# A change to a kernel

A Trainium2 kernel in raw Bass. Each change is traced through the code before it is run; then its result is given, and at the end why.

## The inputs

From the reference program:

~~~python
kernel_name = 'mk_adj_resnorm_d1_adj_r2_9b4b28'
_drawn_inputs = setup_inputs
def setup_inputs(seed: int=0):
    np.random.seed(seed)
    _w = jnp.asarray
    def _rec_inputs():
        import jax
        import jax.numpy as jnp
        _gk = jax.random.key(seed)
        x = -0.0005207 + 1.001 * jax.random.normal(jax.random.fold_in(_gk, 1), (4096, 128), jnp.float32)
        _a = jax.random.bernoulli(jax.random.fold_in(_gk, 2), 0.000976562, (4096, 4096))
        _a = jnp.logical_or(_a, jnp.eye(4096, dtype=bool))
        _af = _a.astype(jnp.float32)
        _af = _af * jax.random.uniform(jax.random.fold_in(_gk, 3), (4096, 4096), jnp.float32, 0.05, 1)
        adj = _af
        return (x, adj)
    x, adj = _rec_inputs()
    def _L0_gnn_setup():
        import jax, jax.numpy as jnp
        import numpy as np
        N, IN_DIM, HID = (4096, 128, 128)
        def _gcn_layer(x, adj, W, b):
            d_inv_sqrt = (jnp.sum(adj, axis=1) + 1e-09) ** (-0.5)
            msg = d_inv_sqrt[:, None] * adj * d_inv_sqrt[None, :] @ x
            return jax.nn.relu(msg @ W + b)
        key = jax.random.key(seed)
        ks = jax.random.split(key, 9)
        feature_x = jax.random.normal(ks[0], (N, IN_DIM), dtype=jnp.float32)
        spatial_x = jax.random.normal(ks[1], (N, IN_DIM), dtype=jnp.float32)
        adj = jax.random.uniform(ks[2], (N, N), dtype=jnp.float32)
        s_in = 1.0 / np.sqrt(IN_DIM)
        s_hid = 1.0 / np.sqrt(2 * HID)
        W_f = jax.random.uniform(ks[3], (IN_DIM, HID), dtype=jnp.float32, minval=-s_in, maxval=s_in)
        b_f = jax.random.uniform(ks[4], (HID,), dtype=jnp.float32, minval=-s_in, maxval=s_in)
        W_s = jax.random.uniform(ks[5], (IN_DIM, HID), dtype=jnp.float32, minval=-s_in, maxval=s_in)
        b_s = jax.random.uniform(ks[6], (HID,), dtype=jnp.float32, minval=-s_in, maxval=s_in)
        W_att = jax.random.uniform(ks[7], (2 * HID, 1), dtype=jnp.float32, minval=-s_hid, maxval=s_hid)
        b_att = jax.random.uniform(ks[8], (1,), dtype=jnp.float32, minval=-s_hid, maxval=s_hid)
        return {'feature_x': feature_x, 'spatial_x': spatial_x, 'adj': adj, 'W_f': W_f, 'b_f': b_f, 'W_s': W_s, 'b_s': b_s, 'W_att': W_att, 'b_att': b_att}
    _L0_gnn_all = _L0_gnn_setup()
    _L0_gnn_in = {k: v for k, v in _L0_gnn_all.items() if k in ('spatial_x', 'W_f', 'b_f', 'W_s', 'b_s', 'W_att', 'b_att')}
    del _L0_gnn_all
    return {'x': x, 'adj': adj, 'L0_gnn_spatial_x': _L0_gnn_in['spatial_x'], 'L0_gnn_W_f': _L0_gnn_in['W_f'], 'L0_gnn_b_f': _L0_gnn_in['b_f'], 'L0_gnn_W_s': _L0_gnn_in['W_s'], 'L0_gnn_b_s': _L0_gnn_in['b_s'], 'L0_gnn_W_att': _L0_gnn_in['W_att'], 'L0_gnn_b_att': _L0_gnn_in['b_att']}
def setup_inputs(seed=0):
    import zlib
    import numpy as np
    out = dict(_drawn_inputs(seed))
    spreads = {}
    factors = {'L0_gnn_b_f': 3.271, 'L0_gnn_b_s': 2.998, 'L0_gnn_W_att': 5.685}
    for name, (base, spread) in spreads.items():
        noise = np.random.default_rng([zlib.crc32(name.encode()), seed]).standard_normal(out[name].shape)
        drawn = base * np.exp(spread * noise) if base else spread * noise
        out[name] = jnp.asarray(drawn.astype(out[name].dtype))
    for name, factor in factors.items():
        out[name] = (out[name] * factor).astype(out[name].dtype)
    return out
~~~

## The kernel

This version passes the check below.

~~~python
from contextlib import ExitStack
import concourse.bass as bass
from concourse import mybir
ALU = mybir.AluOpType
ACT = mybir.ActivationFunctionType
AX = mybir.AxisListType
F32 = mybir.dt.float32
F32R = mybir.dt.float32r
P = 128
IB = 512
GT = 4
RAWS = 3
SPLITS = 3
NATS = 3
YRING = 8
ROWS = 12
HALVED = 10
WARM = 10
def plan(T):
    G = T // GT
    FRONT = T - 2 * GT
    runs, items = [], []
    def add_runs(gs, tiles, pairs):
        new = [len(runs) + i for i in range(len(gs))]
        runs.extend((g, tiles, pair, (0, IB)) for g, pair in zip(gs, pairs))
        return new
    def column(new, tiles):
        blocks = [(e, t) for e in new for t in tiles]
        items.extend(blocks[i:i + 4] for i in range(0, len(blocks), 4))
    def spread(new, tiles):
        items.extend([(e, t) for e in new] for t in tiles)
    sets = [[0, 1, 2, 3], [4, 6, 5, 7]]
    for n, tiles in enumerate([[0], [0, 1], [1, 2], [2, 3], [3, 4, 5]]):
        spread(add_runs(sets[n % 2], tiles, range(4)), tiles)
    for n in range(3, FRONT // 2):
        old, fresh = [2 * n - 2, 2 * n - 1], [2 * n, 2 * n + 1]
        new = add_runs(sets[n % 2], old + fresh, range(4))
        column(new, old)
        spread(new, fresh)
    tiles = [FRONT - 2, FRONT - 1]
    column(add_runs(sets[0], tiles, [0, 1, 2, 0]), tiles)
    first = len(runs)
    s6, s7 = list(range(FRONT, FRONT + GT)), list(range(FRONT + GT, T))
    runs.extend((g, s6 + s7, (g + 1) % 3, (0, IB)) for g in range(G - 1))
    runs.append((G - 1, s6 + s7, 2, (0, IB // 2)))
    runs.append((G - 1, s6 + s7, 0, (IB // 2, IB)))
    order = [(0, s6), (1, s6), (0, s7), (1, s7)] + [(g, s) for g in range(2, G - 1) for s in (s6, s7)]
    order += [(G - 1, s6 + s7), (G, s6 + s7)]
    items.extend([(first + g, t) for t in s] for g, s in order)
    return runs, items
def build(nc, At, adj, xs_in, W_f, W_s, b_f, b_s, W_att, b_att, out):
    N = adj.shape[0]
    F = W_f.shape[0]
    H = W_f.shape[1]
    H2 = 2 * H
    T = N // P
    G = T // GT
    assert F == P and H == P and T % GT == 0 and G == 8
    runs, items = plan(T)
    K = len(items)
    FINAL = K - 2 * G
    FIRST_LAST = len(runs) - G - 1
    BLK = GT * IB
    assert K == T * G // GT
    def sweeps(k):
        order, i = [], 0
        while i < len(items[k]):
            n = i
            while n < len(items[k]) and items[k][n][0] == items[k][i][0]:
                n += 1
            order += [(j, half) for half in range(2) for j in range(i, n)]
            i = n
        return order
    done_no, last_signal, end_item = {}, {}, {}
    for k in range(K):
        for j, half in sweeps(k):
            e, t = items[k][j]
            if t == runs[e][1][-1]:
                done_no[e, half] = len(done_no) + 1
                last_signal[k] = ("half", len(done_no))
                end_item[e] = k
        j, half = sweeps(k)[-1]
        e, t = items[k][j]
        if t != runs[e][1][-1]:
            last_signal[k] = ("early", 1 + sum(s == "early" for s, n in last_signal.values()))
    evac_order = sorted(range(len(runs)), key=lambda e: done_no[e, 0])
    evac_no = {e: i for i, e in enumerate(evac_order)}
    ends = [end_item[FIRST_LAST + g] for g in range(G - 1)]
    def same_pair_before(e):
        return max((evac_no[d] for d in range(e) if runs[d][2] == runs[e][2]), default=None)
    def same_group_before(e):
        return max((evac_no[d] for d in range(e) if runs[d][0] == runs[e][0]), default=None)
    BY_COLUMN = [G - 2, G - 1]
    FULL = (G - 2) * GT
    SUMMED = range(GT, 5 * GT)
    parts = {k: [] for k in range(K)}
    parts[0], parts[2] = [0, 1], [2, 3]
    parts[4], parts[6], parts[8], parts[9] = [4, 5], [6, 7], [8, 9], [10, 11]
    for n in range(12, 30):
        parts[n - 2].append(n)
    for n in range(30, 2 * FULL + 2 * GT):
        parts[28 + (n - 30) * 4 // 5].append(n)
    def tile_of(n):
        return n // 2 if n < 2 * FULL else FULL + n - 2 * FULL
    def last_part(r):
        return 2 * r + 1 if r < FULL else 2 * FULL + r - FULL
    def summed_blocks(k):
        return [j for j, (e, t) in enumerate(items[k])
                if k < FINAL and t in SUMMED and runs[e][0] in BY_COLUMN]
    def blocks_summed(k):
        return sum(len(summed_blocks(i)) for i in range(k + 1))
    SHARES = [(0, 0, N // 4), (1, 0, N // 8), (1, N // 4, N // 8)]
    COLLECT = FINAL - 6
    last_use = {t: max(k for k in range(K) if t in [b[1] for b in items[k]]) for t in range(T)}
    def y_position(r):
        whole = next(k for k in range(K) if last_part(r if r < FULL else r // GT * GT + GT - 1) in parts[k])
        free = last_use[r - YRING] + SPLITS if r >= YRING else 0
        return max(whole, free) if r < FULL else max(whole, free, COLLECT + 4)
    y_at = {k: [] for k in range(K)}
    for r in range(T):
        y_at[y_position(r)].append(r)
    X_AFTER = {y_position(m * GT) - (2 if m == 1 else 4): m for m in range(1, G)}
    assert len(X_AFTER) == G - 1
    H_F, H_S, H_ALL = slice(0, H), slice(H, H2), slice(0, H2)
    DIF = slice(H2, H2 + F)
    L_MIX, L_JOIN, L_SQUARE, L_NORM = 4, 5, 6, 7
    TAIL = G - 1
    LAST = (G - 1) * GT
    HALVES = [range(LAST, LAST + 2), range(LAST + 2, T)]
    OWN_MIX = [LAST - 2, LAST - 1, T - 2]
    BY_VECTOR = [T - 2, *HALVES[0], T - 1]
    POOL_MIX = [r for r in range(T) if r not in OWN_MIX]
    ZRING = 2 * GT
    def group_at(k, lag):
        return next((g for g in range(TAIL) if FINAL + (ends[g] - FINAL) + lag == k), None)
    At_v = At.rearrange("(k p c) -> k p c", p=P, c=BLK)
    adj_v = adj.rearrange("(r p) (h c) -> r h p c", p=P, h=2)
    adj_r = adj.rearrange("(r p) c -> r p c", p=P)
    xs_v = xs_in.rearrange("(m p t f) -> m p t f", p=P, t=GT, f=H2)
    out_v = out.rearrange("(r p) f -> r p f", p=P)
    bf_v = b_f.rearrange("(a h) -> a h", a=1).to_broadcast([P, H])
    bs_v = b_s.rearrange("(a h) -> a h", a=1).to_broadcast([P, H])
    watt_v = W_att.rearrange("h a -> a h").to_broadcast([P, H2])
    batt_v = b_att.rearrange("(a h) -> a h", a=1).to_broadcast([P, 1])
    with ExitStack() as ctx:
        def sb(name, shape, dt=F32):
            return ctx.enter_context(nc.sbuf_tensor(name, shape, dt))
        def ps(name, shape, dt=F32):
            return ctx.enter_context(nc.psum_tensor(name, shape, dt))
        def sem(name):
            return ctx.enter_context(nc.semaphore(name))
        raw = sb("raw", [P, RAWS, BLK])
        nat = sb("nat", [P, NATS, N // 2])
        Ah = sb("Ah", [P, SPLITS, BLK], F32R)
        Al = sb("Al", [P, SPLITS, BLK], F32R)
        acc = sb("acc", [P, G, 2, IB])
        Yh = sb("Yh", [P, YRING, H2], F32R)
        Yl = sb("Yl", [P, YRING, H2], F32R)
        xs = sb("xs", [P, T, H2])
        rs = sb("rs", [P, T, 2])
        rs0 = sb("rs0", [P, 2, 5])
        S = sb("S", [P, len(BY_COLUMN), IB])
        ones = sb("ones", [P, 1])
        dg = sb("dg", [P, T])
        D = sb("D", [P, T])
        mhalf = sb("mhalf", [P, GT])
        epsc = sb("epsc", [P, GT])
        Wfs = sb("Wfs", [P, H2])
        bias = sb("bias", [P, H2])
        watt = sb("watt", [P, H2])
        batt = sb("batt", [P, 1])
        fin = sb("fin", [P, ROWS, H2 + F])
        lg = sb("lg", [P, T])
        att = sb("att", [P, T])
        st6 = sb("st6", [P, 6])
        mv = sb("mv", [P, T, 2])
        vare = sb("vare", [P, T])
        rstd = sb("rstd", [P, T])
        shift = sb("shift", [P, T])
        less = sb("less", [P, T])
        ysum = sb("ysum", [P, T])
        ysq = sb("ysq", [P, T])
        dsum = sb("dsum", [P, T - FULL])
        share = sb("share", [P, GT])
        zero = sb("zero", [P, GT])
        tiny = sb("tiny", [P, GT])
        sums = ps("sums", [P, 4, 2, IB])
        raw_in = [sem(f"raw_in{i}") for i in range(RAWS)]
        raw0_in = [sem("raw0_first"), sem("raw0_second")]
        nat1_first = sem("nat1_first")
        nat_in = [sem(f"nat_in{i}") for i in range(NATS)]
        x_early = [sem("x_first"), sem("x_second")]
        xs_sem = [sem(f"xs_in{i}") for i in range(G)]
        const_in = sem("const_in")
        pool_const = sem("pool_const")
        rs_act = sem("rs_act")
        rs_dve = sem("rs_dve")
        part_ok = sem("part_ok")
        block_sum_ok = sem("block_sum_ok")
        collected = sem("collected")
        column_ok = sem("column_ok")
        dg_ok = sem("dg_ok")
        D_ok = sem("D_ok")
        Yh_ok = sem("Yh_ok")
        Yl_ok = sem("Yl_ok")
        high_ok = sem("high_ok")
        low_ok = sem("low_ok")
        early_done = sem("early_done")
        half_done = sem("half_done")
        evac_ok = sem("evac_ok")
        w_ok = sem("w_ok")
        z_ok = sem("z_ok")
        relu_ok = sem("relu_ok")
        dif_ok = sem("dif_ok")
        res_ok = sem("res_ok")
        own_dif_ok = sem("own_dif_ok")
        own_res_ok = sem("own_res_ok")
        logit_ok = sem("logit_ok")
        ysq_ok = sem("ysq_ok")
        dsum_ok = sem("dsum_ok")
        gate_ok = sem("gate_ok")
        y_ok = sem("y_ok")
        stats_ok = sem("stats_ok")
        aggr_ok = sem("aggr_ok")
        vare_ok = sem("vare_ok")
        last_vare_ok = sem("last_vare_ok")
        last_rstd_ok = sem("last_rstd_ok")
        last_norm_ok = sem("last_norm_ok")
        rstd_ok = sem("rstd_ok")
        less_ok = sem("less_ok")
        shift_ok = sem("shift_ok")
        norm_ok = sem("norm_ok")
        stored = sem("stored")
        block = ctx.enter_context(nc.Block())
        def item_done(eng, k):
            which, n = last_signal[k]
            eng.wait_ge(half_done if which == "half" else early_done, n)
        def raw_here(eng, k, block=0):
            if k == 0:
                eng.wait_ge(raw0_in[block // 2], 16)
            else:
                eng.wait_ge(raw_in[k % RAWS], 16 * (k // RAWS + (0 if k % RAWS == 0 else 1)))
        def pieces(k):
            if k == 0:
                return [(i, i + 1) for i in range(GT)]
            return [(0, 2), (2, GT)] if k < HALVED else [(0, GT)]
        def z_of(r):
            return nat[:, 0, (r % ZRING) * H2:(r % ZRING + 1) * H2]
        def w_sums(r):
            q = r % GT
            bank, c = (q // 2, q % 2) if r < LAST else (q % 2, q // 2)
            return bank, c * H2
        def nat_here(eng, n):
            pieces_in = sum(2 if m >= 2 * FULL else 1 for m in range(n % NATS, n + 1, NATS))
            eng.wait_ge(nat_in[n % NATS], 16 * pieces_in)
        def share_here(eng, i):
            eng.wait_ge(nat1_first if i == 1 else nat_in[SHARES[i][0]], 16)
        def part_summed(eng, n):
            eng.wait_ge(rs_act, n + 1 if n < 1 else n + 2)
            if n < 2:
                eng.wait_ge(rs_dve, (1, 3)[n])
        @block.sync
        def _(sp):
            def load_item(k):
                if k >= RAWS:
                    sp.wait_ge(low_ok, GT * (k - RAWS + 1))
                    if summed_blocks(k - RAWS):
                        sp.wait_ge(block_sum_ok, blocks_summed(k - RAWS))
                if k == 0:
                    sp.dma_start(raw[:, 0, 0:2 * IB], At_v[0, :, 0:2 * IB]).then_inc(raw0_in[0], 16)
                    sp.dma_start(raw[:, 0, 2 * IB:BLK], At_v[0, :, 2 * IB:BLK]).then_inc(raw0_in[1], 16)
                else:
                    sp.dma_start(raw[:, k % RAWS, :], At_v[k]).then_inc(raw_in[k % RAWS], 16)
            def load_part(n):
                r = tile_of(n)
                if n >= NATS:
                    part_summed(sp, n - NATS)
                if n == 1:
                    sp.dma_start(nat[:, 1, 0:N // 4], adj_v[0, 1, :, 0:N // 4]).then_inc(nat1_first, 16)
                    sp.dma_start(nat[:, 1, N // 4:N // 2], adj_v[0, 1, :, N // 4:N // 2]).then_inc(nat_in[1], 16)
                elif r < FULL:
                    sp.dma_start(nat[:, n % NATS, :], adj_v[r, n % 2]).then_inc(nat_in[n % NATS], 16)
                else:
                    a, b = SUMMED[0] * P, (SUMMED[-1] + 1) * P
                    sp.dma_start(nat[:, n % NATS, 0:a], adj_r[r, :, 0:a]).then_inc(nat_in[n % NATS], 16)
                    sp.dma_start(nat[:, n % NATS, a:a + N - b], adj_r[r, :, b:N]).then_inc(nat_in[n % NATS], 16)
            def load_x(m):
                sp.dma_start(xs[:, m * GT:(m + 1) * GT, :], xs_v[m]).then_inc(xs_sem[m], 16)
            sp.dma_start(xs[:, 0:1, :], xs_v[0, :, 0:1, :]).then_inc(x_early[0], 16)
            for k in range(K):
                for n in parts[k]:
                    load_part(n)
                if k == 2:
                    sp.dma_start(xs[:, 1:2, :], xs_v[0, :, 1:2, :]).then_inc(x_early[1], 16)
                if k == 4:
                    sp.dma_start(xs[:, 2:GT, :], xs_v[0, :, 2:GT, :]).then_inc(xs_sem[0], 16)
                load_item(k)
                if k in X_AFTER:
                    load_x(X_AFTER[k])
                if k == FINAL + 1:
                    sp.dma_start(Wfs[:, 0:H], W_f).then_inc(const_in, 16)
                    sp.dma_start(Wfs[:, H:H2], W_s).then_inc(const_in, 16)
                    sp.dma_start(bias[:, 0:H], bf_v).then_inc(const_in, 16)
                    sp.dma_start(bias[:, H:H2], bs_v).then_inc(const_in, 16)
                    sp.dma_start(watt[:, :], watt_v).then_inc(const_in, 16)
                    sp.dma_start(batt[:, :], batt_v).then_inc(const_in, 16)
            for r in [*range(LAST), *BY_VECTOR]:
                if r < LAST:
                    sp.wait_ge(norm_ok, r + 1)
                else:
                    sp.wait_ge(last_norm_ok, BY_VECTOR.index(r) + 1)
                sp.dma_start(out_v[r], xs[:, r, 0:F]).then_inc(stored, 16)
            sp.wait_ge(stored, 16 * T)
        @block.tensor
        def _(pe):
            def block_of(k, j, half):
                e, t = items[k][j]
                g, tiles, pair, (a, b) = runs[e]
                first, last = t == tiles[0], t == tiles[-1]
                to = sums[:, pair, half, 0:b - a]
                hs = slice(half * H, (half + 1) * H)
                cols = slice(j * (b - a), (j + 1) * (b - a))
                high, low = Ah[:, k % SPLITS, cols], Al[:, k % SPLITS, cols]
                pe.matmul(to, Yh[:, t % YRING, hs], high, start=first, stop=False)
                pe.matmul(to, Yl[:, t % YRING, hs], high, start=False, stop=False)
                mm = pe.matmul(to, Yh[:, t % YRING, hs], low, start=False, stop=last)
                if last:
                    mm.then_inc(half_done, 1)
                return mm
            def weigh_tile(r, half):
                bank, c = w_sums(r)
                q = r % GT
                return pe.matmul(sums[:, 3, bank, c + half * H:c + (half + 1) * H],
                                 acc[:, r // GT, half, q * P:(q + 1) * P],
                                 Wfs[:, half * H:(half + 1) * H], start=True, stop=True)
            def weigh(g):
                pe.wait_ge(evac_ok, 2 * (evac_no[FIRST_LAST + g] + 1))
                if g == 0:
                    pe.wait_ge(const_in, 16 * 6)
                else:
                    pe.wait_ge(z_ok, GT * g)
                for r in range(g * GT, (g + 1) * GT):
                    weigh_tile(r, 0)
                    weigh_tile(r, 1).then_inc(w_ok, 1)
            def weigh_half(rows):
                part = HALVES.index(rows)
                evacuated = 2 * evac_no[FIRST_LAST + TAIL + part]
                pe.wait_ge(z_ok, rows[0])
                pe.wait_ge(evac_ok, evacuated + 1)
                for r in rows:
                    weigh_tile(r, 0)
                pe.wait_ge(evac_ok, evacuated + 2)
                for r in rows:
                    weigh_tile(r, 1).then_inc(w_ok, 1)
            def collect():
                pe.wait_ge(block_sum_ok, blocks_summed(FINAL))
                pe.wait_ge(evac_ok, 2 * (max(evac_no[e] for e in range(FIRST_LAST)
                                             if runs[e][2] == 3 and end_item[e] < COLLECT) + 1))
                for i in range(len(BY_COLUMN)):
                    for q in range(GT):
                        c = i * GT + q
                        mm = pe.matmul(sums[:, 3, 0, c:c + 1], S[:, i, q * P:(q + 1) * P], ones[:, :],
                                       start=True, stop=True)
                mm.then_inc(collected, 1)
            pe.wait_ge(pool_const, 7)
            pe.wait_ge(rs_dve, 1)
            for i in range(WARM):
                pe.matmul(sums[:, 3, 1, 0:P], S[:, 0, 0:P], S[:, 0, 0:P], start=True, stop=True)
            started = set()
            y_seen = low_seen = 0
            for k in range(K):
                due = group_at(k, 1)
                for step, (j, half) in enumerate(sweeps(k)):
                    if due == TAIL - 1 and step == len(items[k]):
                        weigh(due)
                    if k == K - 1 and step == GT:
                        weigh_half(HALVES[0])
                    e, t = items[k][j]
                    if t + 1 > y_seen:
                        y_seen = t + 1
                        pe.wait_ge(Yl_ok, y_seen)
                    split = GT * k + next(b for a, b in pieces(k) if j < b) if len(items[k]) == GT else GT * (k + 1)
                    if split > low_seen:
                        low_seen = split
                        pe.wait_ge(low_ok, low_seen)
                    if e not in started:
                        started.add(e)
                        if same_pair_before(e) is not None:
                            pe.wait_ge(evac_ok, 2 * (same_pair_before(e) + 1))
                        if k == COLLECT + 1 and runs[e][2] == 3:
                            pe.wait_ge(column_ok, 1)
                    mm = block_of(k, j, half)
                if last_signal[k][0] == "early":
                    mm.then_inc(early_done, 1)
                if due is not None and due < TAIL - 1:
                    weigh(due)
                if k == COLLECT:
                    collect()
            weigh_half(HALVES[1])
        @block.vector
        def _(dve):
            def low(k, a, b):
                if k >= SPLITS:
                    item_done(dve, k - SPLITS)
                raw_here(dve, k, a)
                dve.wait_ge(high_ok, GT * k + b)
                dve.tensor_tensor(Al[:, k % SPLITS, a * IB:b * IB], raw[:, k % RAWS, a * IB:b * IB],
                                  Ah[:, k % SPLITS, a * IB:b * IB],
                                  ALU.subtract).then_inc(low_ok, b - a)
            def y_low(r):
                dve.wait_ge(Yh_ok, r + 1)
                dve.wait_ge(D_ok, r + 1)
                if r >= YRING:
                    item_done(dve, last_use[r - YRING])
                dve.scalar_tensor_tensor(out=Yl[:, r % YRING, :], in0=xs[:, r, :], scalar=D[:, r:r + 1],
                                         in1=Yh[:, r % YRING, :].bitcast(F32), op0=ALU.mult,
                                         op1=ALU.subtract).then_inc(Yl_ok, 1)
            def evacuate_half(e, half):
                g, tiles, pair, (a, b) = runs[e]
                dve.wait_ge(half_done, done_no[e, half])
                if same_group_before(e) is None:
                    dve.tensor_copy(acc[:, g, half, :], sums[:, pair, half, :]).then_inc(evac_ok, 1)
                else:
                    dve.wait_ge(evac_ok, 2 * same_group_before(e) + half + 1)
                    dve.tensor_tensor(acc[:, g, half, a:b], sums[:, pair, half, 0:b - a], acc[:, g, half, a:b],
                                      ALU.add).then_inc(evac_ok, 1)
            def evacuate(e):
                evacuate_half(e, 0)
                evacuate_half(e, 1)
            def affine(r):
                bank, c = w_sums(r)
                dve.wait_ge(w_ok, 2 * (r // 2 + 1) if r < LAST else r + 1)
                if r == 0:
                    dve.wait_ge(const_in, 16 * 6)
                if r >= ZRING:
                    dve.wait_ge(relu_ok, r - ZRING + 1)
                dve.scalar_tensor_tensor(out=z_of(r), in0=sums[:, 3, bank, c:c + H2],
                                         scalar=D[:, r:r + 1], in1=bias[:, :], op0=ALU.mult,
                                         op1=ALU.add).then_inc(z_ok, 1)
            def logit(r):
                dve.wait_ge(z_ok, r + 1)
                if r >= ZRING:
                    dve.wait_ge(logit_ok, r - ZRING + 1)
                c = (r % ZRING) * H2
                dve.scalar_tensor_tensor(out=nat[:, 1, c:c + H2], in0=z_of(r), scalar=0.0,
                                         in1=watt[:, :], op0=ALU.max, op1=ALU.mult,
                                         accum_out=lg[:, r:r + 1]).then_inc(logit_ok, 1)
            def mix(r):
                f = fin[:, r % ROWS, :]
                dve.wait_ge(relu_ok, r + 1)
                dve.tensor_tensor(f[:, DIF], f[:, H_F], f[:, H_S], ALU.subtract).then_inc(own_dif_ok, 1)
                dve.tensor_tensor(xs[:, r, 0:F], xs[:, r, 0:F], f[:, H_S], ALU.add).then_inc(own_res_ok, 1)
            def mixed(r):
                if r in OWN_MIX:
                    dve.wait_ge(own_dif_ok, OWN_MIX.index(r) + 1)
                    dve.wait_ge(own_res_ok, OWN_MIX.index(r) + 1)
                else:
                    dve.wait_ge(dif_ok, POOL_MIX.index(r) + 1)
                    dve.wait_ge(res_ok, POOL_MIX.index(r) + 1)
            def join(r):
                dve.wait_ge(gate_ok, r + 1)
                mixed(r)
                dve.scalar_tensor_tensor(out=xs[:, r, 0:F], in0=fin[:, r % ROWS, DIF], scalar=att[:, r:r + 1],
                                         in1=xs[:, r, 0:F], op0=ALU.mult, op1=ALU.add,
                                         accum_out=ysum[:, r:r + 1]).then_inc(y_ok, 1)
            def join_last(r):
                n = r - (T - 2)
                dve.wait_ge(gate_ok, r + 1)
                mixed(r)
                dve.scalar_tensor_tensor(out=xs[:, r, 0:F], in0=fin[:, r % ROWS, DIF], scalar=att[:, r:r + 1],
                                         in1=xs[:, r, 0:F], op0=ALU.mult, op1=ALU.add).then_inc(y_ok, 1)
                dve.wait_ge(y_ok, r + 1)
                if n >= 1:
                    dve.wait_ge(aggr_ok, n)
                dve.bn_stats(st6[:, :], xs[:, r, 0:F]).then_inc(stats_ok, 1)
                dve.wait_ge(stats_ok, n + 1)
                dve.bn_aggr(mv[:, r, :], st6[:, :]).then_inc(aggr_ok, 1)
                dve.wait_ge(aggr_ok, n + 1)
                dve.tensor_tensor(vare[:, r:r + 1], mv[:, r, 1:2], epsc[:, 0:1], ALU.add).then_inc(last_vare_ok, 1)
            def normalise_last(r):
                if r in HALVES[0]:
                    dve.wait_ge(rstd_ok, HALVES[0][-1] + 1)
                    dve.wait_ge(less_ok, HALVES[0][-1] + 1)
                    dve.tensor_scalar(xs[:, r, 0:F], xs[:, r, 0:F], less[:, r:r + 1], rstd[:, r:r + 1],
                                      ALU.add, ALU.mult).then_inc(last_norm_ok, 1)
                else:
                    dve.wait_ge(last_rstd_ok, r - (T - 2) + 1)
                    dve.tensor_scalar(xs[:, r, 0:F], xs[:, r, 0:F], mv[:, r, 0:1], rstd[:, r:r + 1],
                                      ALU.subtract, ALU.mult).then_inc(last_norm_ok, 1)
            def of_group(g):
                return range(g * GT, (g + 1) * GT)
            def column_sums():
                dve.wait_ge(collected, 1)
                dve.tensor_copy(rs[:, FULL:T, 1], sums[:, 3, 0, 0:T - FULL]).then_inc(column_ok, 1)
            def own_share(i):
                n, c, width = SHARES[i]
                share_here(dve, i)
                dve.tensor_reduce(rs0[:, 1, i:i + 1], nat[:, n, c + width:c + 2 * width], AX.X,
                                  ALU.add).then_inc(rs_dve, 1)
            for i in range(3):
                own_share(i)
            evacuated = set()
            def evacuate_new(runs_ended):
                for e in runs_ended:
                    if e not in evacuated:
                        evacuated.add(e)
                        evacuate(e)
            for k in range(K):
                ended = [e for e in evac_order if end_item[e] == k - 2]
                ending = [e for e in evac_order if end_item[e] == k - 1]
                if k < HALVED:
                    evacuate_new(ending[:2])
                else:
                    if len(ended) == GT:
                        evacuate_new(ended[:3])
                    if len(ending) == GT:
                        evacuate_new(ending[:1])
                for a, b in pieces(k):
                    low(k, a, b)
                    if a == 0:
                        if k >= HALVED and len(ending) == GT:
                            evacuate_new(ending[:2])
                        for r in y_at[k]:
                            y_low(r)
                        if k < HALVED:
                            evacuate_new(ending[:3])
                if k < HALVED:
                    evacuate_new(ending)
                if k == COLLECT + 2:
                    column_sums()
                g = group_at(k, L_JOIN)
                if g is not None:
                    for r in of_group(g):
                        join(r)
                g = group_at(k, L_MIX)
                if g is not None:
                    for r in of_group(g):
                        affine(r)
                    for r in of_group(g):
                        logit(r)
                if k < K - 1:
                    evacuate_new(ended)
            evacuate(FIRST_LAST + TAIL - 1)
            for r in of_group(TAIL - 2):
                join(r)
            evacuate_half(FIRST_LAST + TAIL, 0)
            for r in of_group(TAIL - 1):
                affine(r)
            for r in of_group(TAIL - 1):
                logit(r)
            evacuate_half(FIRST_LAST + TAIL, 1)
            mix(LAST - 2)
            mix(LAST - 1)
            join(LAST - 2)
            join(LAST - 1)
            join(LAST - 4)
            for r in HALVES[0]:
                affine(r)
            join(LAST - 3)
            for r in HALVES[0]:
                logit(r)
            evacuate_half(FIRST_LAST + TAIL + 1, 0)
            evacuate_half(FIRST_LAST + TAIL + 1, 1)
            for r in HALVES[0]:
                join(r)
            for r in HALVES[1]:
                affine(r)
                logit(r)
            mix(T - 2)
            join_last(T - 2)
            join_last(T - 1)
            for r in BY_VECTOR:
                normalise_last(r)
        @block.scalar
        def _(act):
            def high(k):
                if k >= SPLITS:
                    item_done(act, k - SPLITS)
                for a, b in pieces(k):
                    raw_here(act, k, a)
                    act.activation(Ah[:, k % SPLITS, a * IB:b * IB], raw[:, k % RAWS, a * IB:b * IB],
                                   ACT.Copy).then_inc(high_ok, b - a)
                    if a == 0:
                        for r in y_at[k]:
                            y_high(r)
            def row_sum(n):
                r = tile_of(n)
                nat_here(act, n)
                h = n % 2 if r < FULL else 0
                act.activation(nat[:, n % NATS, :], nat[:, n % NATS, :], ACT.Copy,
                               accum_out=rs[:, r, h:h + 1]).then_inc(rs_act, 1)
            def own_share(i):
                n, c, width = SHARES[i]
                share_here(act, i)
                act.activation(nat[:, n, c:c + width], nat[:, n, c:c + width], ACT.Copy,
                               accum_out=rs0[:, 0, i:i + 1]).then_inc(rs_act, 1)
            def y_high(r):
                act.wait_ge(D_ok, r + 1)
                if r < 2:
                    act.wait_ge(x_early[r], 16)
                else:
                    act.wait_ge(xs_sem[r // GT], 16)
                if r >= YRING:
                    item_done(act, last_use[r - YRING])
                act.activation(Yh[:, r % YRING, :], xs[:, r, :], ACT.Copy,
                               scale=D[:, r:r + 1]).then_inc(Yh_ok, 1)
            def relu(r):
                act.wait_ge(z_ok, r + 1)
                if r >= ROWS:
                    act.wait_ge(y_ok, r - ROWS + 1)
                act.activation(fin[:, r % ROWS, H_ALL], z_of(r), ACT.Relu).then_inc(relu_ok, 1)
            def gate(rows):
                a, b = rows[0], rows[-1] + 1
                act.wait_ge(logit_ok, b)
                act.activation(att[:, a:b], lg[:, a:b], ACT.Sigmoid, bias=batt[:, :]).then_inc(gate_ok, b - a)
            def square(r):
                act.wait_ge(less_ok, r + 1)
                act.activation(fin[:, r % ROWS, H_F], xs[:, r, 0:F], ACT.Square, bias=less[:, r:r + 1],
                               accum_out=ysq[:, r:r + 1]).then_inc(ysq_ok, 1)
            def normalise(r):
                act.wait_ge(shift_ok, r + 1)
                act.activation(xs[:, r, 0:F], xs[:, r, 0:F], ACT.Identity,
                               bias=shift[:, r:r + 1], scale=rstd[:, r:r + 1]).then_inc(norm_ok, 1)
            def of_group(g):
                return range(g * GT, (g + 1) * GT)
            for i in range(3):
                own_share(i)
            for k in range(K):
                for n in parts[k]:
                    if n >= 2:
                        row_sum(n)
                high(k)
                if k == FINAL + 4:
                    act.wait_ge(const_in, 16 * 6)
                g = group_at(k, L_JOIN)
                if g is not None:
                    gate(of_group(g))
                g = group_at(k, L_NORM)
                if g is not None:
                    for r in of_group(g):
                        normalise(r)
                g = group_at(k, L_SQUARE)
                if g is not None:
                    for r in of_group(g):
                        square(r)
                g = group_at(k, L_MIX)
                if g is not None:
                    for r in of_group(g):
                        relu(r)
            gate(of_group(TAIL - 2))
            for r in of_group(TAIL - 3):
                normalise(r)
            for r in of_group(TAIL - 2):
                square(r)
            for r in of_group(TAIL - 1):
                relu(r)
            gate(of_group(TAIL - 1))
            for r in of_group(TAIL - 2):
                normalise(r)
            for r in HALVES[0]:
                relu(r)
            square(LAST - 4)
            square(LAST - 3)
            gate(HALVES[0])
            square(LAST - 2)
            square(LAST - 1)
            for r in HALVES[1]:
                relu(r)
                gate([r])
            for r in HALVES[0]:
                square(r)
            for r in of_group(TAIL - 1):
                normalise(r)
        @block.gpsimd
        def _(pool):
            def degree(r):
                part_summed(pool, last_part(r))
                pool.tensor_scalar(dg[:, r:r + 1], rs[:, r, 0:1], rs[:, r, 1:2], 1e-9,
                                   ALU.add, ALU.add).then_inc(dg_ok, 1)
                pool.wait_ge(dg_ok, r + 1)
                pool.tensor_tensor(D[:, r:r + 1], dg[:, r:r + 1], mhalf[:, 0:1], ALU.pow).then_inc(D_ok, 1)
            def first_degree():
                for i in range(3):
                    pool.wait_ge(rs_act, i + 1)
                    pool.wait_ge(rs_dve, i + 1)
                    if i == 0:
                        pool.tensor_scalar(rs0[:, 0, 3:4], rs0[:, 0, 0:1], rs0[:, 1, 0:1], 1e-9,
                                           ALU.add, ALU.add).then_inc(part_ok, 1)
                    elif i == 1:
                        pool.wait_ge(part_ok, 1)
                        pool.tensor_scalar(rs0[:, 0, 4:5], rs0[:, 0, 1:2], rs0[:, 1, 1:2], rs0[:, 0, 3:4],
                                           ALU.add, ALU.add).then_inc(part_ok, 1)
                    else:
                        pool.wait_ge(part_ok, 2)
                        pool.tensor_scalar(dg[:, 0:1], rs0[:, 0, 2:3], rs0[:, 1, 2:3], rs0[:, 0, 4:5],
                                           ALU.add, ALU.add).then_inc(dg_ok, 1)
                pool.wait_ge(dg_ok, 1)
                pool.tensor_tensor(D[:, 0:1], dg[:, 0:1], mhalf[:, 0:1], ALU.pow).then_inc(D_ok, 1)
            def last_degrees(rows):
                a, b = rows[0], rows[-1] + 1
                part_summed(pool, last_part(b - 1))
                pool.wait_ge(column_ok, 1)
                pool.tensor_tensor(dsum[:, a - FULL:b - FULL], rs[:, a:b, 0], rs[:, a:b, 1],
                                   ALU.add).then_inc(dsum_ok, b - a)
                pool.wait_ge(dsum_ok, b - FULL)
                pool.tensor_tensor(dg[:, a:b], dsum[:, a - FULL:b - FULL], tiny[:, 0:b - a],
                                   ALU.add).then_inc(dg_ok, b - a)
                pool.wait_ge(dg_ok, b)
                pool.tensor_tensor(D[:, a:b], dg[:, a:b], mhalf[:, 0:b - a], ALU.pow).then_inc(D_ok, b - a)
            def sum_block(k, j):
                g = runs[items[k][j][0]][0] - BY_COLUMN[0]
                n = blocks_summed(k - 1) + summed_blocks(k).index(j)
                raw_here(pool, k)
                if n >= 1:
                    pool.wait_ge(block_sum_ok, n)
                pool.tensor_tensor(S[:, g, :], S[:, g, :], raw[:, k % RAWS, j * IB:(j + 1) * IB],
                                   ALU.add).then_inc(block_sum_ok, 1)
            def mix(r):
                f = fin[:, r % ROWS, :]
                pool.wait_ge(relu_ok, r + 1)
                pool.tensor_tensor(f[:, DIF], f[:, H_F], f[:, H_S], ALU.subtract).then_inc(dif_ok, 1)
                pool.tensor_tensor(xs[:, r, 0:F], xs[:, r, 0:F], f[:, H_S], ALU.add).then_inc(res_ok, 1)
            def mean(rows):
                a, b = rows[0], rows[-1] + 1
                pool.wait_ge(y_ok, b)
                pool.tensor_tensor(less[:, a:b], ysum[:, a:b], share[:, 0:b - a], ALU.mult).then_inc(less_ok, b - a)
            def deviation(rows):
                a, b = rows[0], rows[-1] + 1
                pool.wait_ge(ysq_ok, b)
                pool.tensor_scalar(vare[:, a:b], ysq[:, a:b], 1.0 / F, 1e-5, ALU.mult,
                                   ALU.add).then_inc(vare_ok, b - a)
                pool.wait_ge(vare_ok, b)
                pool.tensor_tensor(rstd[:, a:b], vare[:, a:b], mhalf[:, 0:b - a], ALU.pow).then_inc(rstd_ok, b - a)
                if a >= LAST:
                    return
                pool.wait_ge(rstd_ok, b)
                pool.wait_ge(less_ok, b)
                pool.tensor_tensor(shift[:, a:b], less[:, a:b], rstd[:, a:b], ALU.mult).then_inc(shift_ok, b - a)
            def last_deviation(rows):
                a, b = rows[0], rows[-1] + 1
                pool.wait_ge(last_vare_ok, b - (T - 2))
                pool.tensor_tensor(rstd[:, a:b], vare[:, a:b], mhalf[:, 0:b - a],
                                   ALU.pow).then_inc(last_rstd_ok, b - a)
            pool.memset(mhalf[:, :], -0.5).then_inc(pool_const, 1)
            pool.memset(epsc[:, :], 1e-5).then_inc(pool_const, 1)
            pool.memset(zero[:, :], 0.0).then_inc(pool_const, 1)
            pool.memset(S[:, :, :], 0.0).then_inc(pool_const, 1)
            pool.memset(ones[:, :], 1.0).then_inc(pool_const, 1)
            pool.memset(tiny[:, :], 1e-9).then_inc(pool_const, 1)
            pool.memset(share[:, :], -1.0 / F).then_inc(pool_const, 1)
            pool.wait_ge(pool_const, 7)
            first_degree()
            for k in range(2, FINAL):
                for r in range(1, FULL):
                    if last_part(r) in parts[k]:
                        degree(r)
                for j in summed_blocks(k):
                    sum_block(k, j)
            last_degrees(range(FULL, FULL + GT))
            last_degrees(range(FULL + GT, T))
            def of_group(g):
                return range(g * GT, (g + 1) * GT)
            for g in range(TAIL):
                if g >= 1:
                    mean(of_group(g - 1))
                    deviation(of_group(g - 1))
                for r in of_group(g):
                    if r not in OWN_MIX:
                        mix(r)
            mix(HALVES[0][0])
            mean(of_group(TAIL - 1))
            mix(HALVES[0][1])
            mean(HALVES[0])
            deviation(of_group(TAIL - 1))
            mix(T - 1)
            last_deviation([T - 2])
            deviation(HALVES[0])
            last_deviation([T - 1])
def kernel(**inputs):
    import numpy as np
    import concourse.bacc as bacc
    from concourse.bass_utils import run_bass_kernel_spmd
    nc = bacc.Bacc("TRN2", target_bir_lowering=False, num_devices=1)
    adj = np.ascontiguousarray(inputs["adj"])
    T = adj.shape[0] // P
    runs, items = plan(T)
    At = np.empty((len(items), P, GT * IB), adj.dtype)
    for k, blocks in enumerate(items):
        for j, (e, t) in enumerate(blocks):
            g, tiles, pair, (a, b) = runs[e]
            At[k, :, j * (b - a):(j + 1) * (b - a)] = adj[g * IB + a:g * IB + b, t * P:(t + 1) * P].T
    both = np.concatenate([inputs["x"], inputs["L0_gnn_spatial_x"]], axis=1)
    both = both.reshape(T // GT, GT, P, -1).transpose(0, 2, 1, 3)
    arrays = {"in_At": At.reshape(-1), "in_adj": adj, "in_xs": np.ascontiguousarray(both).reshape(-1)}
    for name in ["W_f", "W_s", "b_f", "b_s", "W_att", "b_att"]:
        arrays[f"in_{name}"] = np.ascontiguousarray(inputs[f"L0_gnn_{name}"])
    args = [nc.dram_tensor(name, a.shape, F32, kind="ExternalInput").ap() for name, a in arrays.items()]
    args.append(nc.dram_tensor("out", inputs["x"].shape, F32, kind="ExternalOutput").ap())
    build(nc, *args)
    return run_bass_kernel_spmd(nc, [arrays], core_ids=[0]).results[0]["out"]
~~~

## The check

Each version is built for the chip and then run in the instruction-level simulator with its race detector on. The run must end, and the outputs must be finite and agree with the reference within bounds. A version can fail by a data race, a semaphore race, a deadlock, NaN or inf, wrong values, a read of memory that it has not written, or a refusal by the build. The simulator fills memory that was never written with NaN and refuses most reads of bytes that still belong to an earlier tile.

## Change 1, to the kernel above

~~~diff
--- before.py
+++ after.py
@@ -44,7 +44,8 @@
     runs.extend((g, s6 + s7, (g + 1) % 3, (0, IB)) for g in range(G - 1))
     runs.append((G - 1, s6 + s7, 2, (0, IB // 2)))
     runs.append((G - 1, s6 + s7, 0, (IB // 2, IB)))
-    order = [(0, s6), (1, s6), (0, s7), (1, s7)] + [(g, s) for g in range(2, G - 1) for s in (s6, s7)]
+    order = [(0, s6), (1, s6), (2, s6), (0, s7), (1, s7), (3, s6), (2, s7), (3, s7)]
+    order += [(g, s) for g in range(4, G - 1) for s in (s6, s7)]
     order += [(G - 1, s6 + s7), (G, s6 + s7)]
     items.extend([(first + g, t) for t in s] for g, s in order)
     return runs, items
@@ -92,14 +93,18 @@
         return max((evac_no[d] for d in range(e) if runs[d][0] == runs[e][0]), default=None)
     BY_COLUMN = [G - 2, G - 1]
     FULL = (G - 2) * GT
-    SUMMED = range(GT, 5 * GT)
+    SUMMED = range(0, FULL)
+    PLAIN = [(a, b) for a, b in ((0, SUMMED[0] * P), ((SUMMED[-1] + 1) * P, N)) if a < b]
+    PLAIN_COLS = sum(b - a for a, b in PLAIN)
     parts = {k: [] for k in range(K)}
     parts[0], parts[2] = [0, 1], [2, 3]
     parts[4], parts[6], parts[8], parts[9] = [4, 5], [6, 7], [8, 9], [10, 11]
     for n in range(12, 30):
         parts[n - 2].append(n)
-    for n in range(30, 2 * FULL + 2 * GT):
-        parts[28 + (n - 30) * 4 // 5].append(n)
+    for n in range(30, 2 * FULL):
+        parts[n - 3].append(n)
+    for i in range(2 * GT):
+        parts[FINAL - 3 + i // 2].append(2 * FULL + i)
     def tile_of(n):
         return n // 2 if n < 2 * FULL else FULL + n - 2 * FULL
     def last_part(r):
@@ -110,12 +115,12 @@
     def blocks_summed(k):
         return sum(len(summed_blocks(i)) for i in range(k + 1))
     SHARES = [(0, 0, N // 4), (1, 0, N // 8), (1, N // 4, N // 8)]
-    COLLECT = FINAL - 6
+    COLLECT = FINAL - 2
     last_use = {t: max(k for k in range(K) if t in [b[1] for b in items[k]]) for t in range(T)}
     def y_position(r):
         whole = next(k for k in range(K) if last_part(r if r < FULL else r // GT * GT + GT - 1) in parts[k])
         free = last_use[r - YRING] + SPLITS if r >= YRING else 0
-        return max(whole, free) if r < FULL else max(whole, free, COLLECT + 4)
+        return max(whole, free) if r < FULL else max(whole, free, COLLECT + 2 + (r - FULL) // GT)
     y_at = {k: [] for k in range(K)}
     for r in range(T):
         y_at[y_position(r)].append(r)
@@ -251,7 +256,7 @@
             bank, c = (q // 2, q % 2) if r < LAST else (q % 2, q // 2)
             return bank, c * H2
         def nat_here(eng, n):
-            pieces_in = sum(2 if m >= 2 * FULL else 1 for m in range(n % NATS, n + 1, NATS))
+            pieces_in = sum(len(PLAIN) if m >= 2 * FULL else 1 for m in range(n % NATS, n + 1, NATS))
             eng.wait_ge(nat_in[n % NATS], 16 * pieces_in)
         def share_here(eng, i):
             eng.wait_ge(nat1_first if i == 1 else nat_in[SHARES[i][0]], 16)
@@ -281,9 +286,10 @@
                 elif r < FULL:
                     sp.dma_start(nat[:, n % NATS, :], adj_v[r, n % 2]).then_inc(nat_in[n % NATS], 16)
                 else:
-                    a, b = SUMMED[0] * P, (SUMMED[-1] + 1) * P
-                    sp.dma_start(nat[:, n % NATS, 0:a], adj_r[r, :, 0:a]).then_inc(nat_in[n % NATS], 16)
-                    sp.dma_start(nat[:, n % NATS, a:a + N - b], adj_r[r, :, b:N]).then_inc(nat_in[n % NATS], 16)
+                    c = 0
+                    for a, b in PLAIN:
+                        sp.dma_start(nat[:, n % NATS, c:c + b - a], adj_r[r, :, a:b]).then_inc(nat_in[n % NATS], 16)
+                        c += b - a
             def load_x(m):
                 sp.dma_start(xs[:, m * GT:(m + 1) * GT, :], xs_v[m]).then_inc(xs_sem[m], 16)
             sp.dma_start(xs[:, 0:1, :], xs_v[0, :, 0:1, :]).then_inc(x_early[0], 16)
@@ -387,15 +393,13 @@
                         started.add(e)
                         if same_pair_before(e) is not None:
                             pe.wait_ge(evac_ok, 2 * (same_pair_before(e) + 1))
-                        if k == COLLECT + 1 and runs[e][2] == 3:
-                            pe.wait_ge(column_ok, 1)
                     mm = block_of(k, j, half)
+                    if k == COLLECT and step == GT - 1:
+                        collect()
                 if last_signal[k][0] == "early":
                     mm.then_inc(early_done, 1)
                 if due is not None and due < TAIL - 1:
                     weigh(due)
-                if k == COLLECT:
-                    collect()
             weigh_half(HALVES[1])
         @block.vector
         def _(dve):
@@ -526,7 +530,7 @@
                             evacuate_new(ending[:3])
                 if k < HALVED:
                     evacuate_new(ending)
-                if k == COLLECT + 2:
+                if k == COLLECT + 1:
                     column_sums()
                 g = group_at(k, L_JOIN)
                 if g is not None:
@@ -586,8 +590,8 @@
             def row_sum(n):
                 r = tile_of(n)
                 nat_here(act, n)
-                h = n % 2 if r < FULL else 0
-                act.activation(nat[:, n % NATS, :], nat[:, n % NATS, :], ACT.Copy,
+                h, width = (n % 2, N // 2) if r < FULL else (0, PLAIN_COLS)
+                act.activation(nat[:, n % NATS, 0:width], nat[:, n % NATS, 0:width], ACT.Copy,
                                accum_out=rs[:, r, h:h + 1]).then_inc(rs_act, 1)
             def own_share(i):
                 n, c, width = SHARES[i]
@@ -750,7 +754,7 @@
             pool.memset(share[:, :], -1.0 / F).then_inc(pool_const, 1)
             pool.wait_ge(pool_const, 7)
             first_degree()
-            for k in range(2, FINAL):
+            for k in range(1, FINAL):
                 for r in range(1, FULL):
                     if last_part(r) in parts[k]:
                         degree(r)
~~~

### Trace

1. Hunks, in order.
- `order`: final items resequenced for runs 0..3; touches PSUM pairs 0..2 and `ends`.
- `SUMMED = range(0, FULL)`, `PLAIN`, `PLAIN_COLS`: which columns are summed through `S`.
- `parts`: item positions of the `adj` loads in `nat`.
- `COLLECT = FINAL - 2`, `y_position`: place of the column collection and of `Yh`/`Yl` tiles 24..31.
- `nat_here`: counts on `nat_in`.
- `load_part`: one DMA per `PLAIN` range.
- Tensor queue: `column_ok` wait removed, `collect()` moved inside item `COLLECT`.
- Vector queue: `column_sums()` at `COLLECT + 1`.
- `row_sum`: narrower width.
- Pool: item loop starts at 1.

2. Item numbers. T=32, G=8, FRONT=24. The first five sets give 1+2+2+2+3=10 items (0..9). Each n in 3..11 gives 2 column and 2 spread items, 36 in all (10..45). The closing set gives items 46 and 47. So FINAL=48. The last part has 8+6+2=16 items, so K=64 and the assert holds. The new order is 48 (0,s6), 49 (1,s6), 50 (2,s6), 51 (0,s7), 52 (1,s7), 53 (3,s6), 54 (2,s7), 55 (3,s7), then 56 (4,s6) onward.

3. Do the interleaved runs collide on a pair? Final pairs are g0:1, g1:2, g2:0, g3:1, g4:2, g5:0. Pair 1 ends at 51 and is restarted at 53. Pair 2 ends at 52 and is restarted at 56. Pair 0 ends at 54 and is restarted at 58. Each start waits on `2 * (same_pair_before(e) + 1)`. The overlaps are on different pairs, hence different banks. Closed.

4. Row-sum coverage. `SUMMED` covers columns 0..3071 and `PLAIN` drops the empty (0,0), leaving [(3072, 4096)], so `PLAIN_COLS`=1024. `load_part` writes `nat[..., 0:1024]` with one increment of 16, and `row_sum` reads width 1024 into half 0. `nat_here` uses `len(PLAIN)`=1. The halves add to 4096 columns. Closed.

5. Can the loads stall? n=30..47 go to items 27..44, and 48..55 go to 45..48 in twos. At item 47, n=53 needs part 50 summed, which ScalarE does at item 46 before `high(46)`. At item 48, n=55 needs part 52, done at item 47 after `high(46)`, whose raw data SP loaded earlier. Closed.

6. Y positions. Tiles 24..27: the last part is 51, in item 46; the slot is free by 42; COLLECT+2=48, so item 48. Tiles 28, 29 fall at 49. Tiles 30, 31 are at 47+3=50. Item 51 is the first to use s7, so the order suits PE. `X_AFTER` keeps seven distinct keys: m=6 gives 44 and m=7 gives 45, past the earlier ones. Tile `D` values for 24..31 need `column_ok`, which leads to the collection.

7. First summed blocks. Item 0 holds groups 0..3 only. Item 1 holds groups 4,6,5,7 with tile 0, so Pool now executes `sum_block(1, 1)` and `sum_block(1, 3)`. `raw_here` waits `raw_in[1] >= 16`, and the reload of that slot at item 4 waits on `block_sum_ok`. The raw side closes. The `S` side is another question: PE's warm-up reads `S[:, 0, 0:P]` after `pool_const` 7 and `rs_dve` 1. Pool's first block sum into `S[:, 0, :]` waits on `pool_const`, `rs_act`, `rs_dve`, `part_ok`, `dg_ok` and `raw_in[1]`. None of these comes from PE, and SP's load of item 1 waits for nothing. Formerly the first summed item was 10, whose load waits `low_ok >= 32`, thus `low(7)` and PE's item 4. The new pair is unordered. The warm result is discarded, and the raw data for item 1 follow about 3 MiB of earlier transfers, so real overlap is doubtful; the missing order is nevertheless a fault.

8. Collection, PE side. COLLECT=46. After step 3 of item 46, `collect()` waits `block_sum_ok` for all 48 blocks; the last are in item 45, which Pool can sum without PE. It then waits `evac_ok` for the latest pair-3 run with `end_item[e] < COLLECT`. The n=11 set has runs on pairs 0..3 for groups 4,6,5,7, all with last tile 23, so all end in item 45. The pair-3 run is the fourth. There are 20+36=56 runs up to it, so `evac_no` is 55 and the threshold is 112.

9. Collection, VectorE side, by hand.
- k=46: `ending` is the four runs ended at 45. `evacuate_new(ending[:1])`, `low(46)`, `evacuate_new(ending[:2])`. Two of the four are done; count 108.
- k=47: `ended` is those four, so `evacuate_new(ended[:3])` issues the third; count 110. `ending` holds the two runs ended in item 46, length 2, so nothing is evacuated for it. `low(47)` waits `item_done(44)`, which PE has passed.
- Then `if k == COLLECT + 1: column_sums()` issues `dve.wait_ge(collected, 1)`.
- Only afterwards comes `if k < K - 1: evacuate_new(ended)`, which would evacuate the fourth run and bring 112.

10. Could another path evacuate the fourth run first? `sweeps(45)` orders blocks by j, each being its own run, so `evac_order` keeps pair 3 last and `[:3]` excludes it. `evac_ok` is incremented only on VectorE, whose queue is strict FIFO by the Trainium skill's TensorE page. `collected` is incremented only by the last matmul in `collect()`, behind the wait for 112. PE waits for 112 while VectorE holds at 110 waiting for `collected`. The cycle is closed. In the earlier version the pair-3 run ended at 41, was evacuated by the end of k=43, and `column_sums` stood at k=44, so it did not arise.

11. Remaining place: the removed `column_ok` wait guarded reuse of pair 3 by a later run. With COLLECT=46 no later run takes pair 3, and `weigh(0)` follows Y work that depends on `D` through `column_ok`. Closed.

12. Weighing. Two faults stand: the unordered warm-up read of `S` against Pool's write at item 1, and the wait cycle between `collect()` and `column_sums()`. The first comes earlier in the program and could be reported as a race. The second needs no timing at all and blocks every schedule: `evac_ok` 110 against 112. The forecast is a hang, with a reported race on `S` as the alternative.

Verdict before the run: it deadlocks (chance of passing: 2 in 100).

### Result

The version failed with a data race.

~~~text
RaceCondition: Single-core race (core 0)
WRITE(S) without proper synchronization with prior op READ(S) which is PE instruction #10, but this WRITE is only synchronized with PE instructions through #0.
Prior Instruction I-408 :  PE Matmult out=[dt.float32@sums_set+3584:[[4096, 128], [1, 128]]] in=[dt.float32@S_set:[[1024, 128], [1, 128]], dt.float32@S_set:[[1024, 128], [1, 128]]] start_tensor_calc=True stop_tensor_calc=True tile_size=(128, 128) tile_position=(0, 0) 
Current Instruction I-4115 :  PL TensorTensor wait:S[raw_in1]>=16 out=[dt.float32@S_set:[[1024, 128], [1, 512]]] in=[dt.float32@S_set:[[1024, 128], [1, 512]], dt.float32@raw_set+2560:[[6144, 128], [1, 512]]] op=AluOpType.add  update:S[block_sum_ok]++1
~~~

## Trying a fix

Step 7 found it: PE's warm-up matmul I-408 reads `S[:, 0, 0:P]`, and Pool's I-4115, waiting only on `raw_in1>=16`, overwrites it in item 1. Pool must wait for warm-up completion. The unprinted cycle of steps 8 to 10, 112 against 110, needs evacuation before `column_sums()`.

~~~diff
--- before.py
+++ after.py
@@ -205,4 +205,5 @@
         collected = sem("collected")
         column_ok = sem("column_ok")
+        warmed = sem("warmed")
         dg_ok = sem("dg_ok")
         D_ok = sem("D_ok")
@@ -372,5 +373,6 @@
             pe.wait_ge(rs_dve, 1)
             for i in range(WARM):
-                pe.matmul(sums[:, 3, 1, 0:P], S[:, 0, 0:P], S[:, 0, 0:P], start=True, stop=True)
+                mm = pe.matmul(sums[:, 3, 1, 0:P], S[:, 0, 0:P], S[:, 0, 0:P], start=True, stop=True)
+            mm.then_inc(warmed, 1)
             started = set()
             y_seen = low_seen = 0
@@ -532,4 +534,5 @@
                     evacuate_new(ending)
                 if k == COLLECT + 1:
+                    evacuate_new(ended)
                     column_sums()
                 g = group_at(k, L_JOIN)
@@ -755,4 +758,5 @@
             pool.wait_ge(pool_const, 7)
             first_degree()
+            pool.wait_ge(warmed, 1)
             for k in range(1, FINAL):
                 for r in range(1, FULL):
~~~

The last warm-up matmul releases Pool, so its reads of `S` precede every block sum. PE needs only `pool_const` 7 and `rs_dve` 1 first, so no cycle arises. VectorE evacuates the fourth run of item 45 before waiting for `collected`, bringing `evac_ok` to 112; the later call skips it. The new waits of runs 0 to 3 and `weigh` also trace through. The remaining risk is an ordering in the moved tail that the race stopped the run from reaching. Chance of passing: 87 in 100.

The patched version passed the check.

The run confirms that the two repairs together pass; neither was tested alone, and the patched version was not run on a chip. `warmed` supplies the missing order, and the extra `evacuate_new(ended)` brings `evac_ok` to 112 before VectorE waits. Both keep the whole change; Pool's block sums, and the degrees queued behind them, now start only after the warm-up.

## Why change 1 failed

The deciding rule comes from the message: a write must be synchronized with the prior read, whatever the timing. Before the change, the first summed item was 10, whose load waited `low_ok` for 32, hence `low(7)` and PE's item 4, behind the warm-up. The second rule: a queue must not wait for a signal whose producer waits for an increment that the same queue issues later.

On a chip this race alone should do no harm (not run). The product is discarded, since pair 3's first real matmul has `start=True`, and a read cannot damage Pool's write. The wait cycle behind it would hang a chip.

The trace in hindsight. Step 12 went wrong. Step 7 had found the unordered pair and the earlier protection, but weakened it with "real overlap is doubtful". Step 12 then put the hang first because it "needs no timing at all". The missing order needs no timing either, and item 1 is reached long before item 46; step 12 itself said that the race comes earlier in the program.

Recounting steps 8 to 10 bears out the cycle. No run shows it: the race was reported instead, and the patched version evacuates the fourth run of item 45 before `column_sums()` waits on `collected`.

To carry over. When a change moves a write of a buffer to an earlier item, look for a wait chain from every earlier reader, warm-up reads with discarded results included. If an engine's read has none, and no drain or barrier orders the pair either, forecast the race ahead of a hang that lies many items later.
